# First full kernel: 40-table gather, pairwise field interaction with three-way bf16 splits, and the top MLP, hand-synchronised over five engines

A Trainium2 kernel in raw Bass, reviewed for correctness before it was run.

## The reference

~~~python
import numpy as np
import jax
import jax.numpy as jnp
def _softmax(x, axis=-1):
    return jax.nn.softmax(x, axis=axis)
def _gelu(x):
    return jax.nn.gelu(x, approximate=True)
def _silu(x):
    return jax.nn.silu(x)
def _sigmoid(x):
    return jax.nn.sigmoid(x)
def _layernorm(x, axis=-1, eps=1e-05):
    m = jnp.mean(x, axis=axis, keepdims=True)
    v = jnp.var(x, axis=axis, keepdims=True)
    return (x - m) / jnp.sqrt(v + eps)
def _scatter_add(tgt, idx, src, axis=0):
    return tgt.at[idx].add(src)
def _segment_sum(src, seg, n):
    return jax.ops.segment_sum(src, seg, n)
kernel_name = 'mk_dlrm_tower_d1_rec_r8_bd6c0c'
def setup_inputs(seed: int=0):
    np.random.seed(seed)
    _w = jnp.asarray
    def _rec_inputs():
        import jax
        import jax.numpy as jnp
        _tk = jax.random.key(seed)
        dense_ctx = jax.random.normal(jax.random.fold_in(_tk, 190), (2048, 16), jnp.float32)
        ids = jnp.stack([jax.random.randint(jax.random.fold_in(_tk, 200 + f), (2048,), 0, v, jnp.int32) for f, v in enumerate([1250, 125000, 125000, 1000, 1250, 12500, 12500, 12500, 1250, 1250, 12500, 125000, 1250, 1000, 1250, 1250, 125000, 1000, 1250, 12500, 12500, 1000, 12500, 12500, 1000, 1250, 1000, 12500, 12500, 1250, 12500, 1000, 125000, 1250, 1000, 1000, 1250, 1250, 1250, 1000])], axis=1)
        tbl_0 = 0.05 * jax.random.normal(jax.random.fold_in(_tk, 500 + 0), (1250, 32), jnp.float32)
        tbl_1 = 0.05 * jax.random.normal(jax.random.fold_in(_tk, 500 + 1), (125000, 32), jnp.float32)
        tbl_2 = 0.05 * jax.random.normal(jax.random.fold_in(_tk, 500 + 2), (125000, 32), jnp.float32)
        tbl_3 = 0.05 * jax.random.normal(jax.random.fold_in(_tk, 500 + 3), (1000, 32), jnp.float32)
        tbl_4 = 0.05 * jax.random.normal(jax.random.fold_in(_tk, 500 + 4), (1250, 32), jnp.float32)
        tbl_5 = 0.05 * jax.random.normal(jax.random.fold_in(_tk, 500 + 5), (12500, 32), jnp.float32)
        tbl_6 = 0.05 * jax.random.normal(jax.random.fold_in(_tk, 500 + 6), (12500, 32), jnp.float32)
        tbl_7 = 0.05 * jax.random.normal(jax.random.fold_in(_tk, 500 + 7), (12500, 32), jnp.float32)
        tbl_8 = 0.05 * jax.random.normal(jax.random.fold_in(_tk, 500 + 8), (1250, 32), jnp.float32)
        tbl_9 = 0.05 * jax.random.normal(jax.random.fold_in(_tk, 500 + 9), (1250, 32), jnp.float32)
        tbl_10 = 0.05 * jax.random.normal(jax.random.fold_in(_tk, 500 + 10), (12500, 32), jnp.float32)
        tbl_11 = 0.05 * jax.random.normal(jax.random.fold_in(_tk, 500 + 11), (125000, 32), jnp.float32)
        tbl_12 = 0.05 * jax.random.normal(jax.random.fold_in(_tk, 500 + 12), (1250, 32), jnp.float32)
        tbl_13 = 0.05 * jax.random.normal(jax.random.fold_in(_tk, 500 + 13), (1000, 32), jnp.float32)
        tbl_14 = 0.05 * jax.random.normal(jax.random.fold_in(_tk, 500 + 14), (1250, 32), jnp.float32)
        tbl_15 = 0.05 * jax.random.normal(jax.random.fold_in(_tk, 500 + 15), (1250, 32), jnp.float32)
        tbl_16 = 0.05 * jax.random.normal(jax.random.fold_in(_tk, 500 + 16), (125000, 32), jnp.float32)
        tbl_17 = 0.05 * jax.random.normal(jax.random.fold_in(_tk, 500 + 17), (1000, 32), jnp.float32)
        tbl_18 = 0.05 * jax.random.normal(jax.random.fold_in(_tk, 500 + 18), (1250, 32), jnp.float32)
        tbl_19 = 0.05 * jax.random.normal(jax.random.fold_in(_tk, 500 + 19), (12500, 32), jnp.float32)
        tbl_20 = 0.05 * jax.random.normal(jax.random.fold_in(_tk, 500 + 20), (12500, 32), jnp.float32)
        tbl_21 = 0.05 * jax.random.normal(jax.random.fold_in(_tk, 500 + 21), (1000, 32), jnp.float32)
        tbl_22 = 0.05 * jax.random.normal(jax.random.fold_in(_tk, 500 + 22), (12500, 32), jnp.float32)
        tbl_23 = 0.05 * jax.random.normal(jax.random.fold_in(_tk, 500 + 23), (12500, 32), jnp.float32)
        tbl_24 = 0.05 * jax.random.normal(jax.random.fold_in(_tk, 500 + 24), (1000, 32), jnp.float32)
        tbl_25 = 0.05 * jax.random.normal(jax.random.fold_in(_tk, 500 + 25), (1250, 32), jnp.float32)
        tbl_26 = 0.05 * jax.random.normal(jax.random.fold_in(_tk, 500 + 26), (1000, 32), jnp.float32)
        tbl_27 = 0.05 * jax.random.normal(jax.random.fold_in(_tk, 500 + 27), (12500, 32), jnp.float32)
        tbl_28 = 0.05 * jax.random.normal(jax.random.fold_in(_tk, 500 + 28), (12500, 32), jnp.float32)
        tbl_29 = 0.05 * jax.random.normal(jax.random.fold_in(_tk, 500 + 29), (1250, 32), jnp.float32)
        tbl_30 = 0.05 * jax.random.normal(jax.random.fold_in(_tk, 500 + 30), (12500, 32), jnp.float32)
        tbl_31 = 0.05 * jax.random.normal(jax.random.fold_in(_tk, 500 + 31), (1000, 32), jnp.float32)
        tbl_32 = 0.05 * jax.random.normal(jax.random.fold_in(_tk, 500 + 32), (125000, 32), jnp.float32)
        tbl_33 = 0.05 * jax.random.normal(jax.random.fold_in(_tk, 500 + 33), (1250, 32), jnp.float32)
        tbl_34 = 0.05 * jax.random.normal(jax.random.fold_in(_tk, 500 + 34), (1000, 32), jnp.float32)
        tbl_35 = 0.05 * jax.random.normal(jax.random.fold_in(_tk, 500 + 35), (1000, 32), jnp.float32)
        tbl_36 = 0.05 * jax.random.normal(jax.random.fold_in(_tk, 500 + 36), (1250, 32), jnp.float32)
        tbl_37 = 0.05 * jax.random.normal(jax.random.fold_in(_tk, 500 + 37), (1250, 32), jnp.float32)
        tbl_38 = 0.05 * jax.random.normal(jax.random.fold_in(_tk, 500 + 38), (1250, 32), jnp.float32)
        tbl_39 = 0.05 * jax.random.normal(jax.random.fold_in(_tk, 500 + 39), (1000, 32), jnp.float32)
        _rk = jax.random.fold_in(_tk, 7)
        W_top1 = 0.0354441 * jax.random.normal(jax.random.fold_in(_tk, 801), (796, 512), jnp.float32)
        W_top2 = 0.0441942 * jax.random.normal(jax.random.fold_in(_tk, 802), (512, 256), jnp.float32)
        W_top3 = 0.0625 * jax.random.normal(jax.random.fold_in(_tk, 803), (256, 1), jnp.float32)
        b_top1 = jnp.zeros((512,), jnp.float32)
        b_top2 = jnp.zeros((256,), jnp.float32)
        return (dense_ctx, ids, tbl_0, tbl_1, tbl_2, tbl_3, tbl_4, tbl_5, tbl_6, tbl_7, tbl_8, tbl_9, tbl_10, tbl_11, tbl_12, tbl_13, tbl_14, tbl_15, tbl_16, tbl_17, tbl_18, tbl_19, tbl_20, tbl_21, tbl_22, tbl_23, tbl_24, tbl_25, tbl_26, tbl_27, tbl_28, tbl_29, tbl_30, tbl_31, tbl_32, tbl_33, tbl_34, tbl_35, tbl_36, tbl_37, tbl_38, tbl_39, W_top1, b_top1, W_top2, b_top2, W_top3)
    dense_ctx, ids, tbl_0, tbl_1, tbl_2, tbl_3, tbl_4, tbl_5, tbl_6, tbl_7, tbl_8, tbl_9, tbl_10, tbl_11, tbl_12, tbl_13, tbl_14, tbl_15, tbl_16, tbl_17, tbl_18, tbl_19, tbl_20, tbl_21, tbl_22, tbl_23, tbl_24, tbl_25, tbl_26, tbl_27, tbl_28, tbl_29, tbl_30, tbl_31, tbl_32, tbl_33, tbl_34, tbl_35, tbl_36, tbl_37, tbl_38, tbl_39, W_top1, b_top1, W_top2, b_top2, W_top3 = _rec_inputs()
    def _L0_rec_setup():
        import itertools
        import jax, jax.numpy as jnp
        import numpy as np
        B, F, D = (512, 40, 32)
        P = F * (F - 1) // 2
        def _pair_indices(num_fields):
            pairs = np.array(list(itertools.combinations(range(num_fields), 2)), dtype=np.int32)
            return (pairs[:, 0], pairs[:, 1])
        key = jax.random.key(seed)
        k1, k2 = jax.random.split(key)
        x = jax.random.normal(k1, (B, F, D), dtype=jnp.float32)
        W = jax.random.normal(k2, (P, D, D), dtype=jnp.float32) * 0.05
        return {'x': x, 'W': W}
    _L0_rec_all = _L0_rec_setup()
    _L0_rec_in = {k: v for k, v in _L0_rec_all.items() if k in ('W',)}
    del _L0_rec_all
    return {'dense_ctx': dense_ctx, 'ids': ids, 'tbl_0': tbl_0, 'tbl_1': tbl_1, 'tbl_2': tbl_2, 'tbl_3': tbl_3, 'tbl_4': tbl_4, 'tbl_5': tbl_5, 'tbl_6': tbl_6, 'tbl_7': tbl_7, 'tbl_8': tbl_8, 'tbl_9': tbl_9, 'tbl_10': tbl_10, 'tbl_11': tbl_11, 'tbl_12': tbl_12, 'tbl_13': tbl_13, 'tbl_14': tbl_14, 'tbl_15': tbl_15, 'tbl_16': tbl_16, 'tbl_17': tbl_17, 'tbl_18': tbl_18, 'tbl_19': tbl_19, 'tbl_20': tbl_20, 'tbl_21': tbl_21, 'tbl_22': tbl_22, 'tbl_23': tbl_23, 'tbl_24': tbl_24, 'tbl_25': tbl_25, 'tbl_26': tbl_26, 'tbl_27': tbl_27, 'tbl_28': tbl_28, 'tbl_29': tbl_29, 'tbl_30': tbl_30, 'tbl_31': tbl_31, 'tbl_32': tbl_32, 'tbl_33': tbl_33, 'tbl_34': tbl_34, 'tbl_35': tbl_35, 'tbl_36': tbl_36, 'tbl_37': tbl_37, 'tbl_38': tbl_38, 'tbl_39': tbl_39, 'W_top1': W_top1, 'b_top1': b_top1, 'W_top2': W_top2, 'b_top2': b_top2, 'W_top3': W_top3, 'L0_rec_W': _L0_rec_in['W']}
def reference(dense_ctx, ids, tbl_0, tbl_1, tbl_2, tbl_3, tbl_4, tbl_5, tbl_6, tbl_7, tbl_8, tbl_9, tbl_10, tbl_11, tbl_12, tbl_13, tbl_14, tbl_15, tbl_16, tbl_17, tbl_18, tbl_19, tbl_20, tbl_21, tbl_22, tbl_23, tbl_24, tbl_25, tbl_26, tbl_27, tbl_28, tbl_29, tbl_30, tbl_31, tbl_32, tbl_33, tbl_34, tbl_35, tbl_36, tbl_37, tbl_38, tbl_39, W_top1, b_top1, W_top2, b_top2, W_top3, L0_rec_W):
    import jax
    import jax.numpy as jnp
    def _L0_rec_ref(x, W):
        import itertools
        import jax, jax.numpy as jnp
        import numpy as np
        B, F, D = (512, 40, 32)
        P = F * (F - 1) // 2
        def _pair_indices(num_fields):
            pairs = np.array(list(itertools.combinations(range(num_fields), 2)), dtype=np.int32)
            return (pairs[:, 0], pairs[:, 1])
        fi, fj = _pair_indices(x.shape[1])
        S = W + jnp.swapaxes(W, 1, 2)
        xi = x[:, fi, :]
        xj = x[:, fj, :]
        out = jnp.einsum('bpd,pde,bpe->bp', xi, S, xj)
        return out
    e = jnp.stack([tbl_0[ids[:, 0]], tbl_1[ids[:, 1]], tbl_2[ids[:, 2]], tbl_3[ids[:, 3]], tbl_4[ids[:, 4]], tbl_5[ids[:, 5]], tbl_6[ids[:, 6]], tbl_7[ids[:, 7]], tbl_8[ids[:, 8]], tbl_9[ids[:, 9]], tbl_10[ids[:, 10]], tbl_11[ids[:, 11]], tbl_12[ids[:, 12]], tbl_13[ids[:, 13]], tbl_14[ids[:, 14]], tbl_15[ids[:, 15]], tbl_16[ids[:, 16]], tbl_17[ids[:, 17]], tbl_18[ids[:, 18]], tbl_19[ids[:, 19]], tbl_20[ids[:, 20]], tbl_21[ids[:, 21]], tbl_22[ids[:, 22]], tbl_23[ids[:, 23]], tbl_24[ids[:, 24]], tbl_25[ids[:, 25]], tbl_26[ids[:, 26]], tbl_27[ids[:, 27]], tbl_28[ids[:, 28]], tbl_29[ids[:, 29]], tbl_30[ids[:, 30]], tbl_31[ids[:, 31]], tbl_32[ids[:, 32]], tbl_33[ids[:, 33]], tbl_34[ids[:, 34]], tbl_35[ids[:, 35]], tbl_36[ids[:, 36]], tbl_37[ids[:, 37]], tbl_38[ids[:, 38]], tbl_39[ids[:, 39]]], axis=1)
    z = _L0_rec_ref(e, L0_rec_W)
    z = z.reshape(z.shape[0], -1)
    h = jnp.concatenate([z, dense_ctx], axis=1)
    h = jnp.maximum(h @ W_top1 + b_top1, 0.0)
    h = jnp.maximum(h @ W_top2 + b_top2, 0.0)
    y = h @ W_top3
    return y
_drawn_inputs = setup_inputs
def setup_inputs(seed=0):
    import zlib
    import numpy as np
    out = dict(_drawn_inputs(seed))
    spreads = {'b_top1': (0.0, 0.1), 'b_top2': (0.0, 0.1)}
    factors = {'tbl_0': 8.0,
     'tbl_1': 8.0,
     'tbl_2': 8.0,
     'tbl_3': 7.489,
     'tbl_4': 8.0,
     'tbl_5': 7.723,
     'tbl_6': 8.0,
     'tbl_7': 7.93,
     'tbl_8': 7.642,
     'tbl_9': 7.384,
     'tbl_10': 7.872,
     'tbl_11': 8.0,
     'tbl_12': 7.153,
     'tbl_13': 7.73,
     'tbl_14': 7.981,
     'tbl_15': 8.0,
     'tbl_16': 8.0,
     'tbl_17': 7.898,
     'tbl_18': 8.0,
     'tbl_19': 8.0,
     'tbl_20': 7.61,
     'tbl_21': 7.973,
     'tbl_22': 8.0,
     'tbl_23': 7.228,
     'tbl_24': 8.0,
     'tbl_25': 8.0,
     'tbl_26': 7.844,
     'tbl_27': 8.0,
     'tbl_28': 8.0,
     'tbl_29': 7.935,
     'tbl_30': 7.918,
     'tbl_31': 7.229,
     'tbl_32': 8.0,
     'tbl_33': 8.0,
     'tbl_34': 8.0,
     'tbl_35': 7.444,
     'tbl_36': 8.0,
     'tbl_37': 8.0,
     'tbl_38': 8.0,
     'tbl_39': 7.619}
    for name, (base, spread) in spreads.items():
        noise = np.random.default_rng([zlib.crc32(name.encode()), seed]).standard_normal(out[name].shape)
        drawn = base * np.exp(spread * noise) if base else spread * noise
        out[name] = jnp.asarray(drawn.astype(out[name].dtype))
    for name, factor in factors.items():
        out[name] = (out[name] * factor).astype(out[name].dtype)
    return out
~~~

## The kernel

A first version; none has passed the check yet.

The kernel processes the 2048 samples in eight groups of 256. It gathers embedding rows with indirect DMAs, splits rows and symmetrised weights into bf16 high, mid and low parts, and keeps all 200 weight tiles resident in SBUF. Each of 55 chunk pairs becomes stacked bf16 matmuls that cover six partial products, a Vector multiply, and selector matmuls that sum over 32 partitions. The MLP of one group runs between the units of the next, and a preparation pipeline with fixed leads feeds chunks ahead of their use.

~~~python
from contextlib import ExitStack
import numpy as np
import concourse.bass as bass
from concourse import mybir
B, F, D = 2048, 40, 32
P = 128
NB = 256
G = B // NB
T = NB // P
FC = P // D
C = F // FC
PARTS = 4
NCTX = 16
N1, N2 = 512, 256
M1, M2 = N1 // P, N2 // P
UNITS = [(ci, cj) for cj in range(C) for ci in range(cj + 1)]
NU = len(UNITS)
START = [c * (c + 1) // 2 for c in range(C + 1)]
UPB = 8
NZ = (NU + 1 + UPB - 1) // UPB
SLOTS = 5
SPLITS = 5
TILES = 2 * C + FC * (NU - C)
CU = TILES // FC
SU = CU // SPLITS
PIECES = M1 + M2 + 1
F32, BF16, I32, U32 = mybir.dt.float32, mybir.dt.bfloat16, mybir.dt.int32, mybir.dt.uint32
ALU, ACT = mybir.AluOpType, mybir.ActivationFunctionType
LEAD_H, LEAD_R, LEAD_L, LEAD_T = 6, 5, 4, 3
PIECE_AT = {1: 0, 2: 1, 4: 2, 5: 3, 6: 4, 8: 5, 9: 6}
SPLIT_AT = {-6: 0, -5: 1, 1: 2, 7: 3, 18: 4}
def tile_of(u, q):
    ci, cj = UNITS[u]
    full = u - cj
    return 2 * cj + q if ci == cj else 2 * C + FC * full + q
def split_of(u):
    return tile_of(u, 0) // (FC * SU)
def fields_of(u, q, s):
    ci, cj = UNITS[u]
    if ci == cj:
        return FC * cj + (s + 1 + q) % FC, FC * cj + s
    return FC * ci + q, FC * cj + s
def n_tiles(u):
    return 2 if UNITS[u][0] == UNITS[u][1] else FC
EARLY = sum(START[c] < LEAD_T for c in range(C))
Y_USES = PIECES + sum(0 <= START[c] - LEAD_T <= max(PIECE_AT) for c in range(C))
def bank_x_uses(g):
    return g * (C + PIECES) + (EARLY - PIECES)
def chunks_at(p, lead):
    own = [(c, False) for c in range(C) if START[c] - lead == p]
    nxt = [(c, True) for c in range(C) if START[c] - lead + NU == p]
    return own + nxt
def build(nc, ids, ctx, w, wt, w1, b1, w2, b2, w3, sel, selc, eyef, tables, out):
    with ExitStack() as stack:
        def sb(name, shape, dt):
            return stack.enter_context(nc.sbuf_tensor(name, shape, dt))
        def ps(name, shape, dt):
            return stack.enter_context(nc.psum_tensor(name, shape, dt))
        def sem(name):
            return stack.enter_context(nc.semaphore(name))
        s_first = sb("s_first", [P, TILES, P], BF16)
        s_second = sb("s_second", [P, TILES, P], BF16)
        w_sum = sb("w_sum", [P, SU, P], F32)
        w_swapped = sb("w_swapped", [P, SU, P], F32)
        s_h = sb("s_h", [P, 2, SU, P], BF16)
        s_m = sb("s_m", [P, 2, SU, P], BF16)
        s_l = sb("s_l", [P, 2, SU, P], BF16)
        idx = sb("idx", [P, C, T * FC], I32)
        rows = sb("rows", [P, SLOTS, T, P], F32)
        parts = sb("parts", [P, 2, T * FC, PARTS, D], BF16)
        rest = sb("rest", [P, 2, T * FC, D], F32)
        x_stack = sb("x_stack", [P, F, NB], BF16)
        x_chunk = sb("x_chunk", [P, SLOTS, NB], F32)
        prod = sb("prod", [P, 2, FC, NB], F32)
        z = sb("z", [P, NZ, NB], F32)
        ctx_t = sb("ctx_t", [P, NB], F32)
        w1_s = sb("w1_s", [P, NZ, N1], F32)
        w2_s = sb("w2_s", [P, M1, N2], F32)
        w3_s = sb("w3_s", [P, M2], F32)
        b1_s = sb("b1_s", [P, M1], F32)
        b2_s = sb("b2_s", [P, M2], F32)
        h1 = sb("h1", [P, M1, NB], F32)
        h2 = sb("h2", [P, M2, NB], F32)
        y_s = sb("y_s", [1, NB], F32)
        sel_s = sb("sel_s", [P, UPB, D], F32)
        selc_s = sb("selc_s", [P, FC, D], F32)
        eye_f = sb("eye_f", [P, P], F32)
        eye_b = sb("eye_b", [P, P], BF16)
        p_y = ps("p_y", [P, 2, FC, NB], F32)
        p_stack = ps("p_stack", [P, FC, NB], BF16)
        p_x = ps("p_x", [P, 512], F32)
        p_z = ps("p_z", [P, 2, 512], F32)
        ids_ready = [sem(f"ids_ready{c}") for c in range(C)]
        gathered = [sem(f"gathered{s}") for s in range(SLOTS)]
        chunk_begun = sem("chunk_begun")
        consts = sem("consts")
        mlp_weights = sem("mlp_weights")
        w_loaded = sem("w_loaded")
        s_summed, s_high, s_rest, s_mid, s_parts = (sem(n) for n in
                                                    ("s_summed", "s_high", "s_rest", "s_mid", "s_parts"))
        s_placed = [sem(f"s_placed{k}") for k in range(SPLITS)]
        zeroed = sem("zeroed")
        eye_cast = sem("eye_cast")
        x_high, x_rest, x_mid, x_low = (sem(n) for n in ("x_high", "x_rest", "x_mid", "x_low"))
        transposed = sem("transposed")
        stack_ready = sem("stack_ready")
        bank_x_read = sem("bank_x_read")
        y_ready = sem("y_ready")
        multiplied = sem("multiplied")
        reduced = sem("reduced")
        ctx_added = sem("ctx_added")
        z_copied = sem("z_copied")
        ctx_loaded = sem("ctx_loaded")
        piece_done = sem("piece_done")
        y_stored = sem("y_stored")
        block = stack.enter_context(nc.Block())
        N_PLACED = 16 * 6 * FC
        def gather_group(pool, g, first):
            for c in range(C):
                slot = c % SLOTS
                pool.wait_ge(ids_ready[c], g * 16 + 16)
                if not first or c >= SLOTS:
                    pool.wait_ge(transposed, g * C + (c - SLOTS + 1))
                pool.sem_inc(chunk_begun, 1)
                for t in range(T):
                    for f in range(FC):
                        k = t * FC + f
                        pool.indirect_dma_start(
                            out=rows[:, slot, t, f * D:(f + 1) * D], out_offset=None,
                            in_=tables[FC * c + f],
                            in_offset=bass.IndirectOffsetOnAxis(ap=idx[:, c, k:k + 1], axis=0),
                        ).then_inc(gathered[slot], 16)
        def gathered_value(g, c):
            per = 16 * T * FC
            return g * (per * C // SLOTS) + per * (c // SLOTS + 1)
        @block.gpsimd
        def _(pool):
            gather_group(pool, 0, True)
            with pool.Fori(1, G) as g:
                gather_group(pool, g, False)
        @block.sync
        def _(sp):
            for c in range(C):
                sp.dma_start(idx[:, c, :], ids[:, 0, c, :]).then_inc(ids_ready[c], 16)
            def load_w(k):
                sp.dma_start(w_sum[:, :, :], w[:, k * SU:(k + 1) * SU, :]).then_inc(w_loaded, 16)
                sp.dma_start(w_swapped[:, :, :], wt[:, k * SU:(k + 1) * SU, :]).then_inc(w_loaded, 16)
            def place(k):
                for q in range(FC):
                    for dst, row, src in ((s_first, 0, s_h), (s_first, 1, s_h), (s_first, 2, s_h),
                                          (s_first, 3, s_m), (s_second, 0, s_l), (s_second, 1, s_m)):
                        tiles = dst[D * row:D * row + D, FC * SU * k:FC * SU * (k + 1), :]
                        sp.dma_start(tiles.rearrange("p (u q) n -> p u q n", q=FC)[:, :, q, :],
                                     src[D * q:D * q + D, k % 2, :, :]).then_inc(s_placed[k], 16)
            def reload_ids(g, c):
                sp.wait_ge(gathered[c % SLOTS], gathered_value(g, c))
                sp.dma_start(idx[:, c, :], ids[:, bass.ds(g + 1, 1), c, :].rearrange("p a k -> p (a k)")).then_inc(ids_ready[c], 16)
            def load_ctx(g):
                sp.dma_start(ctx_t[0:NCTX, :], ctx[:, bass.ds(g * NB, NB)]).then_inc(ctx_loaded, 16)
            def store_y(g, uses):
                sp.wait_ge(bank_x_read, uses)
                sp.dma_start(out[:, bass.ds(g * NB, NB)], y_s[:, :]).then_inc(y_stored, 16)
            load_w(0)
            sp.dma_start(eye_f[:, :], eyef).then_inc(consts, 16)
            sp.dma_start(sel_s[:, :, :], sel).then_inc(consts, 16)
            sp.dma_start(selc_s[:, :, :], selc).then_inc(consts, 16)
            sp.wait_ge(zeroed, 1)
            load_ctx(0)
            for k in range(SPLITS):
                sp.wait_ge(s_parts, k + 1)
                if k + 1 < SPLITS:
                    load_w(k + 1)
                if k == SPLITS - 1:
                    for c in range(C // 2):
                        reload_ids(0, c)
                place(k)
            sp.dma_start(w1_s[:, :, :], w1).then_inc(mlp_weights, 16)
            sp.dma_start(w2_s[:, :, :], w2).then_inc(mlp_weights, 16)
            sp.dma_start(w3_s[:, :], w3).then_inc(mlp_weights, 16)
            sp.dma_start(b1_s[:, :], b1).then_inc(mlp_weights, 16)
            sp.dma_start(b2_s[:, :], b2).then_inc(mlp_weights, 16)
            for c in range(C // 2, C):
                reload_ids(0, c)
            with sp.Fori(1, G - 1) as g:
                sp.wait_ge(ctx_added, g)
                load_ctx(g)
                for c in range(C // 2):
                    reload_ids(g, c)
                store_y(g - 1, bank_x_uses(g) + Y_USES)
                for c in range(C // 2, C):
                    reload_ids(g, c)
            sp.wait_ge(ctx_added, G - 1)
            load_ctx(G - 1)
            store_y(G - 2, bank_x_uses(G - 1) + Y_USES)
            store_y(G - 1, G * (C + PIECES))
            sp.wait_ge(y_stored, 16 * G)
        def split_s_vector(v, k):
            nc.vector.memset(s_second[2 * D:P, FC * SU * k:FC * SU * (k + 1), :]
                             .rearrange("p t n -> p (t n)").bitcast(U32), 0).then_inc(zeroed, 1)
            v.wait_ge(w_loaded, 32 * (k + 1))
            nc.vector.tensor_tensor(w_sum[:, :, :], w_sum[:, :, :], w_swapped[:, :, :],
                                    ALU.add).then_inc(s_summed, 1)
            v.wait_ge(s_high, k + 1)
            nc.vector.tensor_tensor(w_sum[:, :, :], w_sum[:, :, :], s_h[:, k % 2, :, :],
                                    ALU.subtract).then_inc(s_rest, 1)
            v.wait_ge(s_mid, k + 1)
            if k >= 2:
                v.wait_ge(s_placed[k - 2], N_PLACED)
            nc.vector.tensor_tensor(s_l[:, k % 2, :, :], w_sum[:, :, :], s_m[:, k % 2, :, :],
                                    ALU.subtract).then_inc(s_parts, 1)
        def x_rest_step(v, n, c):
            v.wait_ge(x_high, n + 1)
            nc.vector.tensor_tensor(rest[:, c % 2, :, :],
                                    rows[:, c % SLOTS, :, :].rearrange("p t (f d) -> p (t f) d", f=FC),
                                    parts[:, c % 2, :, 0, :], ALU.subtract).then_inc(x_rest, 1)
        def x_low_step(v, n, c):
            v.wait_ge(x_mid, n + 1)
            nc.vector.tensor_tensor(parts[:, c % 2, :, 2, :], rest[:, c % 2, :, :], parts[:, c % 2, :, 1, :],
                                    ALU.subtract).then_inc(x_low, 1)
        def product(v, g, p, first):
            ci, cj = UNITS[p]
            nt = n_tiles(p)
            if ci == 0:
                v.wait_ge(stack_ready, g * C + (cj + 1))
            v.wait_ge(y_ready, g * NU + (p + 1))
            if p >= 2:
                v.wait_ge(reduced, g * NU + (p - 1))
            elif p == 0 and not first:
                v.wait_ge(reduced, g * NU)
            nc.vector.tensor_tensor(
                prod[:, p % 2, 0:nt, :], p_y[:, p % 2, 0:nt, :],
                x_chunk[:, cj % SLOTS, :].unsqueeze(1).broadcast_to([P, nt, NB]),
                ALU.mult).then_inc(multiplied, 1)
        def vector_prepare(v, g, p, last):
            for c, nxt in chunks_at(p, LEAD_L):
                if not (nxt and last):
                    x_low_step(v, (g + 1) * C + c if nxt else g * C + c, c)
            for c, nxt in chunks_at(p, LEAD_R):
                if not (nxt and last):
                    x_rest_step(v, (g + 1) * C + c if nxt else g * C + c, c)
        def vector_group(v, g, first=False, last=False):
            for p in range(NU):
                if first and p in SPLIT_AT:
                    split_s_vector(v, SPLIT_AT[p])
                vector_prepare(v, g, p, last)
                product(v, g, p, first)
        @block.vector
        def _(v):
            nc.vector.memset(ctx_t[:, :], 0.0).then_inc(zeroed, 1)
            for p in range(-LEAD_H, 0):
                if p in SPLIT_AT:
                    split_s_vector(v, SPLIT_AT[p])
                vector_prepare(v, 0, p, False)
            vector_group(v, 0, first=True)
            with v.Fori(1, G - 1) as g:
                vector_group(v, g)
            vector_group(v, G - 1, last=True)
        def split_s_scalar(a, k):
            a.wait_ge(s_summed, k + 1)
            if k >= 2:
                a.wait_ge(s_placed[k - 2], N_PLACED)
            nc.scalar.activation(s_h[:, k % 2, :, :], w_sum[:, :, :], ACT.Copy).then_inc(s_high, 1)
            a.wait_ge(s_rest, k + 1)
            nc.scalar.activation(s_m[:, k % 2, :, :], w_sum[:, :, :], ACT.Copy).then_inc(s_mid, 1)
        def x_high_step(a, g, n, c, young):
            a.wait_ge(gathered[c % SLOTS], gathered_value(g, c))
            if not (young and c < 2):
                a.wait_ge(transposed, n - 1)
            nc.scalar.activation(
                parts[:, c % 2, :, 0:PARTS:PARTS - 1, :],
                rows[:, c % SLOTS, :, :].rearrange("p t (f d) -> p (t f) d", f=FC)
                .unsqueeze(2).broadcast_to([P, T * FC, 2, D]), ACT.Copy).then_inc(x_high, 1)
        def x_mid_step(a, n, c):
            a.wait_ge(x_rest, n + 1)
            nc.scalar.activation(parts[:, c % 2, :, 1, :], rest[:, c % 2, :, :], ACT.Copy).then_inc(x_mid, 1)
        def transposed_out(a, g, n, c, young):
            a.wait_ge(transposed, n + 1)
            if c >= SLOTS:
                a.wait_ge(multiplied, g * NU + START[c - SLOTS + 1])
            elif not young:
                a.wait_ge(multiplied, g * NU - NU + START[c + C - SLOTS + 1])
            nc.scalar.activation(x_chunk[:, c % SLOTS, :], p_x[:, 0:NB], ACT.Copy).then_inc(bank_x_read, 1)
            if not young:
                a.wait_ge(y_ready, g * NU - NU + START[C - 1] + c + 1)
            nc.scalar.activation(x_stack[:, FC * c:FC * (c + 1), :], p_stack[:, :, :],
                                 ACT.Copy).then_inc(stack_ready, 1)
        def z_out(a, g, k):
            if k < NZ - 1:
                a.wait_ge(reduced, g * NU + UPB * (k + 1))
            else:
                a.wait_ge(ctx_added, g + 1)
            nc.scalar.activation(z[:, k, :], p_z[:, k % 2, 0:NB], ACT.Copy).then_inc(z_copied, 1)
        def piece_out(a, g, i, young):
            a.wait_ge(piece_done, g * PIECES + (i + 1))
            if i < M1:
                nc.scalar.activation(h1[:, i, :], p_x[:, 0:NB], ACT.Relu,
                                     bias=b1_s[:, i:i + 1]).then_inc(bank_x_read, 1)
            elif i < M1 + M2:
                m = i - M1
                nc.scalar.activation(h2[:, m, :], p_x[:, 0:NB], ACT.Relu,
                                     bias=b2_s[:, m:m + 1]).then_inc(bank_x_read, 1)
            else:
                if not young:
                    a.wait_ge(y_stored, g * 16)
                nc.scalar.activation(y_s[:, :], p_x[0:1, 0:NB], ACT.Copy).then_inc(bank_x_read, 1)
        def scalar_prepare(a, g, p, first, last):
            for c, nxt in chunks_at(p, LEAD_T):
                if not (nxt and last):
                    gg = g + 1 if nxt else g
                    transposed_out(a, gg, gg * C + c, c, first and not nxt)
            for c, nxt in chunks_at(p, LEAD_R):
                if not (nxt and last):
                    x_mid_step(a, (g + 1) * C + c if nxt else g * C + c, c)
            for c, nxt in chunks_at(p, LEAD_H):
                if not (nxt and last):
                    gg = g + 1 if nxt else g
                    x_high_step(a, gg, gg * C + c, c, first and not nxt)
        def scalar_group(a, g, first=False, last=False, second=False):
            for p in range(NU):
                if first and p in SPLIT_AT:
                    split_s_scalar(a, SPLIT_AT[p])
                scalar_prepare(a, g, p, first, last)
                if not first and p in PIECE_AT:
                    piece_out(a, g - 1, PIECE_AT[p], False)
                for k in range(NZ - 1):
                    if p == UPB * k + UPB + 1:
                        z_out(a, g, k)
            z_out(a, g, NZ - 1)
        @block.scalar
        def _(a):
            a.wait_ge(consts, 48)
            nc.scalar.activation(eye_b[:, :], eye_f[:, :], ACT.Copy).then_inc(eye_cast, 1)
            for p in range(-LEAD_H, 0):
                if p in SPLIT_AT:
                    split_s_scalar(a, SPLIT_AT[p])
                scalar_prepare(a, 0, p, True, False)
            scalar_group(a, 0, first=True)
            a.wait_ge(mlp_weights, 16 * 5)
            with a.Fori(1, G - 1) as g:
                scalar_group(a, g)
            scalar_group(a, G - 1, last=True)
            for i in range(PIECES):
                piece_out(a, G - 1, i, False)
        def transpose_chunk(t, n, c, bank_uses, young):
            t.wait_ge(x_low, n + 1)
            if not (young and c == 0):
                t.wait_ge(stack_ready, n)
                t.wait_ge(bank_x_read, bank_uses)
            for s in range(T):
                for f in range(FC):
                    nc.tensor.transpose(p_stack[:, f, s * P:(s + 1) * P],
                                        parts[:, c % 2, s * FC + f, :, :].rearrange("p a d -> p (a d)"),
                                        eye_b[:, :])
            for s in range(T):
                last = nc.tensor.transpose(p_x[:, s * P:(s + 1) * P], rows[:, c % SLOTS, s, :], eye_f[:, :])
            last.then_inc(transposed, 1)
        def interact(t, g, p, first):
            ci, cj = UNITS[p]
            if ci == 0:
                t.wait_ge(stack_ready, g * C + (cj + 1))
            if first and (p == 0 or split_of(p) > max(split_of(u) for u in range(p))):
                t.wait_ge(s_placed[split_of(p)], N_PLACED)
            if p >= 2:
                t.wait_ge(multiplied, g * NU + (p - 1))
            elif p == 0 and not first:
                t.wait_ge(multiplied, g * NU)
            for q in range(n_tiles(p)):
                tile = tile_of(p, q)
                if ci != cj:
                    x_i = x_stack[:, FC * ci + q, :]
                    nc.tensor.matmul(p_y[:, p % 2, q, :], s_first[:, tile, :], x_i, start=True, stop=False)
                    last = nc.tensor.matmul(p_y[:, p % 2, q, :], s_second[:, tile, :], x_i,
                                            start=False, stop=True)
                else:
                    for weights, begin in ((s_first, True), (s_second, False)):
                        for s in range(FC):
                            x_i = x_stack[:, fields_of(p, q, s)[0], :]
                            last = nc.tensor.matmul(p_y[D * s:D * s + D, p % 2, q, :],
                                                    weights[:, tile, D * s:D * s + D], x_i,
                                                    start=begin, stop=not begin)
            last.then_inc(y_ready, 1)
        def reduce(t, g, p, first):
            k, m = p // UPB, p % UPB
            if m == 0 and k >= 2:
                t.wait_ge(z_copied, g * NZ + (k - 1))
            elif p == 0 and not first:
                t.wait_ge(z_copied, g * NZ)
            t.wait_ge(multiplied, g * NU + (p + 1))
            for q in range(n_tiles(p)):
                begin = not any(n_tiles(u) > q for u in range(UPB * k, p))
                end = k < NZ - 1 and not any(n_tiles(u) > q for u in range(p + 1, UPB * (k + 1)))
                last = nc.tensor.matmul(p_z[D * q:D * q + D, k % 2, 0:NB], sel_s[:, m, :],
                                        prod[:, p % 2, q, :], start=begin, stop=end)
            last.then_inc(reduced, 1)
        def add_ctx(t, g):
            t.wait_ge(ctx_loaded, g * 16 + 16)
            for q in range(FC):
                last = nc.tensor.matmul(p_z[D * q:D * q + D, (NZ - 1) % 2, 0:NB], selc_s[:, q, :], ctx_t[:, :],
                                        start=False, stop=True)
            last.then_inc(ctx_added, 1)
        def dense_piece(t, g, i, bank_uses):
            if i == 0:
                t.wait_ge(z_copied, g * NZ + NZ)
            t.wait_ge(bank_x_read, bank_uses)
            if i < M1:
                for k in range(NZ):
                    last = nc.tensor.matmul(p_x[:, 0:NB], w1_s[:, k, i * P:(i + 1) * P], z[:, k, :],
                                            start=k == 0, stop=k == NZ - 1)
            elif i < M1 + M2:
                m = i - M1
                for k in range(M1):
                    last = nc.tensor.matmul(p_x[:, 0:NB], w2_s[:, k, m * P:(m + 1) * P], h1[:, k, :],
                                            start=k == 0, stop=k == M1 - 1)
            else:
                for k in range(M2):
                    last = nc.tensor.matmul(p_x[0:1, 0:NB], w3_s[:, k:k + 1], h2[:, k, :],
                                            start=k == 0, stop=k == M2 - 1)
            last.then_inc(piece_done, 1)
        def tensor_group(t, g, first=False, last=False):
            uses = EARLY if first else bank_x_uses(g)
            for p in range(NU):
                for c, nxt in chunks_at(p, LEAD_T):
                    if not (nxt and last):
                        transpose_chunk(t, (g + 1) * C + c if nxt else g * C + c, c, uses, False)
                        uses = uses + 1
                if not first and p in PIECE_AT:
                    dense_piece(t, g - 1, PIECE_AT[p], uses)
                    uses = uses + 1
                if p >= 2:
                    reduce(t, g, p - 2, first)
                interact(t, g, p, first)
            reduce(t, g, NU - 2, first)
            reduce(t, g, NU - 1, first)
            add_ctx(t, g)
            return uses
        @block.tensor
        def _(t):
            t.wait_ge(consts, 48)
            t.wait_ge(eye_cast, 1)
            t.wait_ge(zeroed, 2)
            uses = 0
            for p in range(-LEAD_H, 0):
                for c, _nxt in chunks_at(p, LEAD_T):
                    transpose_chunk(t, c, c, uses, True)
                    uses += 1
            tensor_group(t, 0, first=True)
            t.wait_ge(mlp_weights, 16 * 5)
            with t.Fori(1, G - 1) as g:
                tensor_group(t, g)
            uses = tensor_group(t, G - 1, last=True)
            for i in range(PIECES):
                dense_piece(t, G - 1, i, uses + i)
def _layouts():
    pair_of = {}
    for i in range(F):
        for j in range(i + 1, F):
            pair_of[i, j] = pair_of[j, i] = len(pair_of) // 2
    tile_pairs = np.zeros((TILES, FC), np.int64)
    z_pair = np.full(NZ * P, -1, np.int64)
    seen = set()
    for u in range(NU):
        for q in range(n_tiles(u)):
            for s in range(FC):
                pair = pair_of[fields_of(u, q, s)]
                tile_pairs[tile_of(u, q), s] = pair
                if pair not in seen:
                    seen.add(pair)
                    z_pair[(u // UPB) * P + D * q + FC * (u % UPB) + s] = pair
    for r in range(NCTX):
        z_pair[(NU // UPB) * P + D * (r // FC) + FC * (NU % UPB) + r % FC] = F * (F - 1) // 2 + r
    sel = np.zeros((P, UPB, D), np.float32)
    for s in range(FC):
        for m in range(UPB):
            sel[D * s:D * s + D, m, FC * m + s] = 1
    selc = np.zeros((P, FC, D), np.float32)
    for r in range(NCTX):
        selc[r, r // FC, FC * (NU % UPB) + r % FC] = 1
    return tile_pairs, z_pair, sel, selc
def kernel(**inputs):
    import concourse.bacc as bacc
    from concourse.bass_utils import run_bass_kernel_spmd
    tile_pairs, z_pair, sel, selc = _layouts()
    a = {k: np.asarray(v) for k, v in inputs.items()}
    ids = a["ids"].reshape(G, T, P, C, FC).transpose(2, 0, 3, 1, 4).reshape(P, G, C, T * FC)
    w = a["L0_rec_W"][tile_pairs]
    w = w.reshape(CU, FC, FC, D, D)
    w1 = np.zeros((NZ * P, N1), np.float32)
    w1[z_pair >= 0] = a["W_top1"][z_pair[z_pair >= 0]]
    arrays = {
        "ids_in": ids,
        "ctx_in": a["dense_ctx"].T,
        "w_in": w.transpose(1, 3, 0, 2, 4).reshape(P, CU, P),
        "wt_in": w.transpose(1, 4, 0, 2, 3).reshape(P, CU, P),
        "w1_in": w1.reshape(NZ, P, N1).transpose(1, 0, 2),
        "b1_in": a["b_top1"].reshape(M1, P).T,
        "w2_in": a["W_top2"].reshape(M1, P, N2).transpose(1, 0, 2),
        "b2_in": a["b_top2"].reshape(M2, P).T,
        "w3_in": a["W_top3"].reshape(M2, P).T,
        "sel_in": sel,
        "selc_in": selc,
        "eye_in": np.eye(P, dtype=np.float32),
    }
    tables = {f"table{f}_in": a[f"tbl_{f}"] for f in range(F)}
    arrays = {k: np.ascontiguousarray(v) for k, v in {**arrays, **tables}.items()}
    nc = bacc.Bacc("TRN2", target_bir_lowering=False, num_devices=1)
    aps = {k: nc.dram_tensor(k, v.shape, mybir.dt.from_np(v.dtype), kind="ExternalInput").ap()
           for k, v in arrays.items()}
    out = nc.dram_tensor("y_out", (1, B), F32, kind="ExternalOutput").ap()
    build(nc, aps["ids_in"], aps["ctx_in"], aps["w_in"], aps["wt_in"], aps["w1_in"], aps["b1_in"],
          aps["w2_in"], aps["b2_in"], aps["w3_in"], aps["sel_in"], aps["selc_in"], aps["eye_in"],
          [aps[f"table{f}_in"] for f in range(F)], out)
    r = run_bass_kernel_spmd(nc, [arrays], core_ids=[0])
    return r.results[0]["y_out"].reshape(B, 1)
~~~

## The check

The check is the build for the chip, then a run in the instruction-level simulator with its race detector on. The run must end, and the outputs must be finite and agree with the reference within bounds. The ways it can end:

A. it passes
B. a data race: two accesses to the same memory (SBUF, PSUM or DRAM) that nothing orders, a PSUM bank conflict among them
C. a semaphore race: a wait that different increments can meet, or an increment or clear that is not ordered with a wait and can change what the wait sees
D. deadlock or hang: instructions wait on each other for ever, whether the build finds the cycle, the simulator stops, or the run times out
E. NaN or inf turns up in an output or on the way
F. wrong values: finite, but they differ from the reference by more than the check allows
G. a read of memory that was never written or still holds another tile's data, or an access out of bounds
H. the build refuses the kernel: no space, an operand or instruction that the hardware rules do not allow, or a check of the builder such as low-precision accumulation
I. the chip stops the program with an error

## The review, before the run

Space. The SBUF tensors sum to about 209,504 bytes per partition. The Trainium skill's SBUF page leaves about 208 KiB (212,992) after the DMA scratch. PSUM takes 4 + 1 + 1 + 2 = 8 banks, exactly full. Each parity of `p_y` and `p_z` has its own banks.

Shared bank `p_x`. Ten transposes and seven dense pieces use it per group. `bank_x_uses(g)` is 17g − 5, so g=1 gives 12, which is 2 early chunks plus the 10 of group 0. The last group starts at 114 and ends at 129, and seven pieces bring it to 136 = `G * (C + PIECES)`. TensorE and ScalarE take the uses in the same order: transposes at 0, 3, 7, 12…, pieces at 1, 2, 4, 5, 6, 8, 9. `Y_USES` = 7 + 3 = 10 matches the position of the y piece.

Odd NU and NZ. With NU = 55, unit 54 and the next unit 0 share parity 0. `t.wait_ge(multiplied, g * NU)` and `v.wait_ge(reduced, g * NU)` cover both parities. `t.wait_ge(z_copied, g * NZ)` does the same for `p_z`.

Reuse of chunk buffers.
- `rows`: the pool waits for `transposed` of chunk n−5. That follows x_low, x_rest and x_high, so all readers are done.
- `parts` and `rest`: x_high waits `transposed >= n - 1`, so chunk n−2 is finished.
- `x_chunk`: waits for `START[c - SLOTS + 1]` products; the wrapped form for c=4 is START[10] = 55.
- `x_stack`: the last reader of chunk c is unit 45 + c, which the `y_ready` wait covers.
- `idx`: reloaded only after `gathered_value(g, c)`, 128 or 256 above 256g.
- `z`, `h1`, `h2`: ScalarE has waited for the reading pieces' `piece_done` before rewriting; `y_s` has `y_stored`.

Weight staging. Six placements by four q give 24 DMAs, 384 = `N_PLACED`, with one semaphore per split. `s_h`, `s_m` and `s_l` wait for split k−2. First uses are units 0, 8, 21, 32 and 43. The splits run at −6, −5, 1, 7 and 18, so nothing waits on a later step.

Deadlock. Vector at p needs ScalarE work from p−1 or earlier, apart from the paired split steps, and TensorE's `interact(p)`. TensorE needs products up to p−2 and x_low from p−1. ScalarE needs TensorE at p at the latest. The sync loop's `store_y` precedes the reload of c ≥ 5, but those ids are needed only in the next group.

Semaphore counts. No wait aims at part of a set of DMAs in flight together: 48 for consts, 32 per weight load, 80 for the MLP, 128 per gathered chunk. Slot reuse orders one set after the other.

PSUM accumulation. The q groups in `p_z` sit in different 32-partition quadrants; the skill's PSUM page makes the clearing per bank and quadrant. For k=0, q=2 and 3 begin at unit 1, since unit 0 is diagonal. Block 6 is closed by `add_ctx`. Two halves of one `p_y` bank are started in turn, but each is complete before the next start.

Values. Full units are 45 × 16 = 720 pairs and diagonals give 60 distinct ones, 780 in all. Duplicates get zero rows in `w1`. The context lands at slot m = 7 of block 6 on both sides. All `z` rows are written, because selector columns supply zeros. `ctx_t` rows 16 to 127 are zeroed before the load, and `s_second` rows 64 to 127 are zeroed per split. The six bf16 products keep near-fp32 accuracy.

Least trusted: orders that rest on a later instruction of the same engine. The `s_second` memsets of splits 1 to 4 raise `zeroed`, but TensorE waits only for 2. They are ordered through the later `s_parts` increment, the sync queue and `s_placed[k]`. `x_chunk` is likewise published by the following `stack_ready`. In-order completion makes both sound. The column-tiled fp32 matmuls at partition 96 and the uint32 `bitcast` are lesser build risks.

Chances: A 0.71, B 0.07, C 0.03, D 0.04, E 0.01, F 0.03, G 0.02, H 0.08, I 0.01.
Forecast: A.

## The result

The version passed the check.

## Why

The check shows only that the version passes. The account below is a reading of the code. No earlier try and no run with a part left out is shown, so every broken variant named here is not run.

**`p_x`, one bank shared by ten transposes and seven pieces per group.** Each use after the first waits on a running count of reads, as in `t.wait_ge(bank_x_read, bank_uses)`.
- `EARLY` is 2, so a later group starts at 17g − 5, which is 12 for g = 1. Group 0 ends there: 2 early uses, 8 of its own and 2 for the next group.
- TensorE and ScalarE take the uses in one order. The transposes inside the group fall at p = 0, 3, 7, 12 and on, and the pieces at 1, 2, 4, 5, 6, 8, 9, so no step holds both.
- `Y_USES` is 10, exactly the position of the y piece at p = 9.
- One too few in `EARLY` would let TensorE overwrite a bank still being read. One too many would make it wait for a read that never comes.

**The group boundary.** `NU` is 55, so unit 54 and the next unit 0 both use parity 0, and the two-back waits do not cover that step. `t.wait_ge(multiplied, g * NU)` and `v.wait_ge(reduced, g * NU)` do. The first repeats a count that TensorE has already waited for in `reduce` of unit 54, so dropping it alone would not let `interact` write a `p_y` half that Vector still reads. `NZ` is 7, also odd, and `t.wait_ge(z_copied, g * NZ)` covers `p_z` in the same way.

**Rings carried across groups.** `rows` and `x_chunk` use `c % SLOTS`, and `parts` and `rest` use `c % 2`. With ten chunks, both 5 and 2 divide evenly, so the rotation continues unbroken into the next group. The wait `a.wait_ge(transposed, n - 1)` means that chunk n − 2 has left `parts`. The wrapped wait for `x_chunk` at c = 4 uses `START[10]` = 55, the whole previous group.

**Gather and ids.** Each chunk adds 8 × 16 = 128 to its slot's `gathered`. The next set on that slot waits for `transposed`, which comes after the full count was seen. `reload_ids` waits for `gathered_value(g, c)`, so `idx` is not overwritten while a gather may still read it.

**Weight splits.** Twenty-four placements give 384 on a semaphore of their own per split. The later `s_second` memsets are covered by a chain: Vector's `s_parts`, then `sp.wait_ge(s_parts, k + 1)`, then `s_placed[k]`. First uses at units 0, 8, 21, 32 and 43 lie behind splits at −6, −5, 1, 7 and 18.

**Progress.** The leads fall by one per stage: high 6, rest and mid 5, low 4, transpose 3. Vector's preparation at p needs ScalarE from p − 1. ScalarE's `x_mid_step` at p needs Vector's `x_rest_step` of the same p, but neither Vector's preparation and product nor TensorE at p waits for ScalarE work of the same p, so that edge closes no cycle.

**Values.** The stacked rows of x are high, mid, low, high. Against high, high, high, mid and low, mid, zero, zero of the weights they give six partial products. Each of the 780 pairs has one live row in `w1`, and duplicates meet zero rows.

The evidence does not settle the size of the numerical error, the margin in time, or which of these waits the run actually leaned on.

## On a chip

`x_chunk` and the later `s_second` memsets are published by a semaphore on a later instruction of the same engine. The Trainium skill's VectorE page says its pipeline drain is not a data-visibility fence, and nothing shown settles whether these two cases hold on a chip. No chip run is shown.

## The review in hindsight

The forecast was right. The deciding step was replacing the symbols with numbers: 12 for `bank_x_uses(1)`, 129 plus 7 giving 136, 384 for `N_PLACED`, and unit 54 sharing parity 0 with the next unit 0. These closed the main ways a counted wait can be off by one.

The choice of least trusted place was also sound. It traced the `s_second` memsets through `s_parts` and `s_placed[k]` instead of stopping at the wait for `zeroed` at 2.

One real gap lies in the deadlock paragraph. It says that ScalarE needs TensorE at p at the latest and leaves out that `x_mid_step` waits for Vector's `x_rest` of the same p. That edge is harmless because neither Vector's preparation and product nor TensorE at p waits for ScalarE work of the same p; the review stated this for Vector but not for TensorE. The remark on `rows` and `parts` likewise did not say that the rotation carries over because `SLOTS` and 2 divide `C`.

## What to carry to other kernels

In a hand-synchronised pipeline whose loop count is odd against its double buffers, check the first step of the next trip apart from the steady-state wait. Where one PSUM bank serves several kinds of use, list the uses in order on both engines and compare the running count at the start, at the turn of the loop and at the end. For a ring that runs across trips, check that its depth divides the items per trip, or that the first step of the next trip has a wait that covers the whole previous trip. For a set of DMAs on one semaphore, wait for the full count before the next set may start, since the Trainium skill's DMA page says that intermediate values do not tell which bytes have landed.
